# Pacing of the embedding gathers on the GpSimd queue with small spacer memsets

A Trainium2 kernel in raw Bass, reviewed for correctness before it was run.

## The reference

~~~python
import numpy as np
import jax
import jax.numpy as jnp
def _softmax(x, axis=-1):
    return jax.nn.softmax(x, axis=axis)
def _gelu(x):
    return jax.nn.gelu(x, approximate=True)
def _silu(x):
    return jax.nn.silu(x)
def _sigmoid(x):
    return jax.nn.sigmoid(x)
def _layernorm(x, axis=-1, eps=1e-05):
    m = jnp.mean(x, axis=axis, keepdims=True)
    v = jnp.var(x, axis=axis, keepdims=True)
    return (x - m) / jnp.sqrt(v + eps)
def _scatter_add(tgt, idx, src, axis=0):
    return tgt.at[idx].add(src)
def _segment_sum(src, seg, n):
    return jax.ops.segment_sum(src, seg, n)
kernel_name = 'mk_dlrm_tower_d1_rec_r8_d1bef4'
def setup_inputs(seed: int=0):
    np.random.seed(seed)
    _w = jnp.asarray
    def _rec_inputs():
        import jax
        import jax.numpy as jnp
        _tk = jax.random.key(seed)
        dense_ctx = jax.random.normal(jax.random.fold_in(_tk, 190), (2048, 16), jnp.float32)
        ids = jnp.stack([jax.random.randint(jax.random.fold_in(_tk, 200 + f), (2048,), 0, v, jnp.int32) for f, v in enumerate([1250, 1250, 125000, 125000, 1000, 1250, 1250, 1000, 1250, 1000, 1250, 12500, 1250, 12500, 1250, 125000, 1250, 1250, 1250, 1000, 125000, 12500, 125000, 12500, 1000, 1250])], axis=1)
        tbl_0 = 0.05 * jax.random.normal(jax.random.fold_in(_tk, 500 + 0), (1250, 32), jnp.float32)
        tbl_1 = 0.05 * jax.random.normal(jax.random.fold_in(_tk, 500 + 1), (1250, 32), jnp.float32)
        tbl_2 = 0.05 * jax.random.normal(jax.random.fold_in(_tk, 500 + 2), (125000, 32), jnp.float32)
        tbl_3 = 0.05 * jax.random.normal(jax.random.fold_in(_tk, 500 + 3), (125000, 32), jnp.float32)
        tbl_4 = 0.05 * jax.random.normal(jax.random.fold_in(_tk, 500 + 4), (1000, 32), jnp.float32)
        tbl_5 = 0.05 * jax.random.normal(jax.random.fold_in(_tk, 500 + 5), (1250, 32), jnp.float32)
        tbl_6 = 0.05 * jax.random.normal(jax.random.fold_in(_tk, 500 + 6), (1250, 32), jnp.float32)
        tbl_7 = 0.05 * jax.random.normal(jax.random.fold_in(_tk, 500 + 7), (1000, 32), jnp.float32)
        tbl_8 = 0.05 * jax.random.normal(jax.random.fold_in(_tk, 500 + 8), (1250, 32), jnp.float32)
        tbl_9 = 0.05 * jax.random.normal(jax.random.fold_in(_tk, 500 + 9), (1000, 32), jnp.float32)
        tbl_10 = 0.05 * jax.random.normal(jax.random.fold_in(_tk, 500 + 10), (1250, 32), jnp.float32)
        tbl_11 = 0.05 * jax.random.normal(jax.random.fold_in(_tk, 500 + 11), (12500, 32), jnp.float32)
        tbl_12 = 0.05 * jax.random.normal(jax.random.fold_in(_tk, 500 + 12), (1250, 32), jnp.float32)
        tbl_13 = 0.05 * jax.random.normal(jax.random.fold_in(_tk, 500 + 13), (12500, 32), jnp.float32)
        tbl_14 = 0.05 * jax.random.normal(jax.random.fold_in(_tk, 500 + 14), (1250, 32), jnp.float32)
        tbl_15 = 0.05 * jax.random.normal(jax.random.fold_in(_tk, 500 + 15), (125000, 32), jnp.float32)
        tbl_16 = 0.05 * jax.random.normal(jax.random.fold_in(_tk, 500 + 16), (1250, 32), jnp.float32)
        tbl_17 = 0.05 * jax.random.normal(jax.random.fold_in(_tk, 500 + 17), (1250, 32), jnp.float32)
        tbl_18 = 0.05 * jax.random.normal(jax.random.fold_in(_tk, 500 + 18), (1250, 32), jnp.float32)
        tbl_19 = 0.05 * jax.random.normal(jax.random.fold_in(_tk, 500 + 19), (1000, 32), jnp.float32)
        tbl_20 = 0.05 * jax.random.normal(jax.random.fold_in(_tk, 500 + 20), (125000, 32), jnp.float32)
        tbl_21 = 0.05 * jax.random.normal(jax.random.fold_in(_tk, 500 + 21), (12500, 32), jnp.float32)
        tbl_22 = 0.05 * jax.random.normal(jax.random.fold_in(_tk, 500 + 22), (125000, 32), jnp.float32)
        tbl_23 = 0.05 * jax.random.normal(jax.random.fold_in(_tk, 500 + 23), (12500, 32), jnp.float32)
        tbl_24 = 0.05 * jax.random.normal(jax.random.fold_in(_tk, 500 + 24), (1000, 32), jnp.float32)
        tbl_25 = 0.05 * jax.random.normal(jax.random.fold_in(_tk, 500 + 25), (1250, 32), jnp.float32)
        _rk = jax.random.fold_in(_tk, 7)
        W_top1 = 0.0606339 * jax.random.normal(jax.random.fold_in(_tk, 801), (272, 512), jnp.float32)
        W_top2 = 0.0441942 * jax.random.normal(jax.random.fold_in(_tk, 802), (512, 256), jnp.float32)
        W_top3 = 0.0625 * jax.random.normal(jax.random.fold_in(_tk, 803), (256, 1), jnp.float32)
        b_top1 = jnp.zeros((512,), jnp.float32)
        b_top2 = jnp.zeros((256,), jnp.float32)
        return (dense_ctx, ids, tbl_0, tbl_1, tbl_2, tbl_3, tbl_4, tbl_5, tbl_6, tbl_7, tbl_8, tbl_9, tbl_10, tbl_11, tbl_12, tbl_13, tbl_14, tbl_15, tbl_16, tbl_17, tbl_18, tbl_19, tbl_20, tbl_21, tbl_22, tbl_23, tbl_24, tbl_25, W_top1, b_top1, W_top2, b_top2, W_top3)
    dense_ctx, ids, tbl_0, tbl_1, tbl_2, tbl_3, tbl_4, tbl_5, tbl_6, tbl_7, tbl_8, tbl_9, tbl_10, tbl_11, tbl_12, tbl_13, tbl_14, tbl_15, tbl_16, tbl_17, tbl_18, tbl_19, tbl_20, tbl_21, tbl_22, tbl_23, tbl_24, tbl_25, W_top1, b_top1, W_top2, b_top2, W_top3 = _rec_inputs()
    def _L0_rec_setup():
        import jax, jax.numpy as jnp
        import numpy as np
        M_FIELDS = 26
        H1 = 128
        H2 = 128
        BATCH = 256
        EMB_K = 32
        def _cin_layer(x_prev, x0, W, b):
            return jnp.einsum('bik,bjk,hij->bhk', x_prev, x0, W) + b[None, :, None]
        key = jax.random.key(seed)
        k0, k1, k2, k3, k4 = jax.random.split(key, 5)
        inputs = jax.random.normal(k0, (BATCH, M_FIELDS, EMB_K), dtype=jnp.float32)
        W1 = jax.random.normal(k1, (H1, M_FIELDS, M_FIELDS), dtype=jnp.float32) * 0.05
        b1 = jax.random.normal(k2, (H1,), dtype=jnp.float32) * 0.05
        W2 = jax.random.normal(k3, (H2, H1, M_FIELDS), dtype=jnp.float32) * 0.05
        b2 = jax.random.normal(k4, (H2,), dtype=jnp.float32) * 0.05
        return {'inputs': inputs, 'W1': W1, 'b1': b1, 'W2': W2, 'b2': b2}
    _L0_rec_all = _L0_rec_setup()
    _L0_rec_in = {k: v for k, v in _L0_rec_all.items() if k in ('W1', 'b1', 'W2', 'b2')}
    del _L0_rec_all
    return {'dense_ctx': dense_ctx, 'ids': ids, 'tbl_0': tbl_0, 'tbl_1': tbl_1, 'tbl_2': tbl_2, 'tbl_3': tbl_3, 'tbl_4': tbl_4, 'tbl_5': tbl_5, 'tbl_6': tbl_6, 'tbl_7': tbl_7, 'tbl_8': tbl_8, 'tbl_9': tbl_9, 'tbl_10': tbl_10, 'tbl_11': tbl_11, 'tbl_12': tbl_12, 'tbl_13': tbl_13, 'tbl_14': tbl_14, 'tbl_15': tbl_15, 'tbl_16': tbl_16, 'tbl_17': tbl_17, 'tbl_18': tbl_18, 'tbl_19': tbl_19, 'tbl_20': tbl_20, 'tbl_21': tbl_21, 'tbl_22': tbl_22, 'tbl_23': tbl_23, 'tbl_24': tbl_24, 'tbl_25': tbl_25, 'W_top1': W_top1, 'b_top1': b_top1, 'W_top2': W_top2, 'b_top2': b_top2, 'W_top3': W_top3, 'L0_rec_W1': _L0_rec_in['W1'], 'L0_rec_b1': _L0_rec_in['b1'], 'L0_rec_W2': _L0_rec_in['W2'], 'L0_rec_b2': _L0_rec_in['b2']}
def reference(dense_ctx, ids, tbl_0, tbl_1, tbl_2, tbl_3, tbl_4, tbl_5, tbl_6, tbl_7, tbl_8, tbl_9, tbl_10, tbl_11, tbl_12, tbl_13, tbl_14, tbl_15, tbl_16, tbl_17, tbl_18, tbl_19, tbl_20, tbl_21, tbl_22, tbl_23, tbl_24, tbl_25, W_top1, b_top1, W_top2, b_top2, W_top3, L0_rec_W1, L0_rec_b1, L0_rec_W2, L0_rec_b2):
    import jax
    import jax.numpy as jnp
    def _L0_rec_ref(inputs, W1, b1, W2, b2):
        import jax, jax.numpy as jnp
        import numpy as np
        M_FIELDS = 26
        H1 = 128
        H2 = 128
        BATCH = 256
        EMB_K = 32
        def _cin_layer(x_prev, x0, W, b):
            return jnp.einsum('bik,bjk,hij->bhk', x_prev, x0, W) + b[None, :, None]
        x1 = _cin_layer(inputs, inputs, W1, b1)
        x2 = _cin_layer(x1, inputs, W2, b2)
        res = jnp.concatenate([x1, x2], axis=1)
        return jnp.sum(res, axis=-1)
    e = jnp.stack([tbl_0[ids[:, 0]], tbl_1[ids[:, 1]], tbl_2[ids[:, 2]], tbl_3[ids[:, 3]], tbl_4[ids[:, 4]], tbl_5[ids[:, 5]], tbl_6[ids[:, 6]], tbl_7[ids[:, 7]], tbl_8[ids[:, 8]], tbl_9[ids[:, 9]], tbl_10[ids[:, 10]], tbl_11[ids[:, 11]], tbl_12[ids[:, 12]], tbl_13[ids[:, 13]], tbl_14[ids[:, 14]], tbl_15[ids[:, 15]], tbl_16[ids[:, 16]], tbl_17[ids[:, 17]], tbl_18[ids[:, 18]], tbl_19[ids[:, 19]], tbl_20[ids[:, 20]], tbl_21[ids[:, 21]], tbl_22[ids[:, 22]], tbl_23[ids[:, 23]], tbl_24[ids[:, 24]], tbl_25[ids[:, 25]]], axis=1)
    z = _L0_rec_ref(e, L0_rec_W1, L0_rec_b1, L0_rec_W2, L0_rec_b2)
    z = z.reshape(z.shape[0], -1)
    h = jnp.concatenate([z, dense_ctx], axis=1)
    h = jnp.maximum(h @ W_top1 + b_top1, 0.0)
    h = jnp.maximum(h @ W_top2 + b_top2, 0.0)
    y = h @ W_top3
    return y
_drawn_inputs = setup_inputs
def setup_inputs(seed=0):
    import zlib
    import numpy as np
    out = dict(_drawn_inputs(seed))
    spreads = {'b_top1': (0.0, 2.0), 'b_top2': (0.0, 0.8)}
    factors = {'tbl_0': 8.0,
     'tbl_1': 8.0,
     'tbl_2': 8.0,
     'tbl_3': 8.0,
     'tbl_4': 8.0,
     'tbl_5': 8.0,
     'tbl_6': 8.0,
     'tbl_7': 8.0,
     'tbl_8': 8.0,
     'tbl_9': 8.0,
     'tbl_10': 8.0,
     'tbl_11': 8.0,
     'tbl_12': 8.0,
     'tbl_13': 8.0,
     'tbl_14': 8.0,
     'tbl_15': 8.0,
     'tbl_16': 8.0,
     'tbl_17': 8.0,
     'tbl_18': 8.0,
     'tbl_19': 8.0,
     'tbl_20': 8.0,
     'tbl_21': 7.662,
     'tbl_22': 8.0,
     'tbl_23': 8.0,
     'tbl_24': 8.0,
     'tbl_25': 8.0,
     'L0_rec_W1': 8.0,
     'L0_rec_W2': 4.091,
     'dense_ctx': 5.559}
    for name, (base, spread) in spreads.items():
        noise = np.random.default_rng([zlib.crc32(name.encode()), seed]).standard_normal(out[name].shape)
        drawn = base * np.exp(spread * noise) if base else spread * noise
        out[name] = jnp.asarray(drawn.astype(out[name].dtype))
    for name, factor in factors.items():
        out[name] = (out[name] * factor).astype(out[name].dtype)
    return out
~~~

## The kernel before

This version passed the check below.

Parts that the change does not touch are left out, as marked.

~~~python
from contextlib import ExitStack
import concourse.bass as bass
from concourse import mybir
fp32 = mybir.dt.float32
int32 = mybir.dt.int32
bf16 = mybir.dt.bfloat16
fp32r = mybir.dt.float32r
ALU = mybir.AluOpType
ACT = mybir.ActivationFunctionType
NP = 128
B, F, K = 2048, 26, 32
H = 128
ND = 16
N1, N2 = 512, 256
TILES = B // NP
Q = NP // K
GROUPS = NP // Q
HALF = GROUPS // 2
UNIT = 2
UNITS = GROUPS // UNIT
BANK = 512
HF = F // 2
def tri(r):
    return r * (r + 1) // 2
NPAIR = tri(HF)
CONST = NPAIR
FIELD0 = 96
ROWS = FIELD0 + HF
ONE = F
TS = F + 1
LOW = 64
UPPER = CONST + 1 - LOW
SMALL = 7
TALL = 10
P28, N28 = 0, HF - 1
NU_LAST, MU_SMALL, MU_TALL = 0, 1, 1 + SMALL
P1, N1S = P28 + N28, 4
CROSS = [(0, 4), (4, 7), (7, 10), (10, 13)]
ONE_UPPER = [(1, 3), (2, 3)]
NPACK = P1 + N1S
KP = 96 + UPPER
V_ONE, V_P1 = 0, 1
V_OTHER = V_P1 + N1S
V_OWN = V_OTHER + HF
V_P28 = V_OWN + HF - SMALL
NV = V_P28 + N28
PARTS = 3
SHORTS = 10
PER_BANK = 5
MARK_UNITS = (1, 4, 6, 8, 10, 12, 14, 15)
MARK_TERMS = (6, 12, 18, 24, 30)
def short_fields(rows):
    return sorted(range(F), key=lambda f: rows[f])[:SHORTS]
def build(nc, dense_ctx, ids, short_ids, tables, W_top1, b_top1, W_top2, b_top2, W_top3, W1, b1, W2, b2, out):
    ctx = ExitStack()
    with ctx:
        def sb(name, shape, dt=fp32):
            return ctx.enter_context(nc.sbuf_tensor(name, shape, dt))
        def sem(name):
            return ctx.enter_context(nc.semaphore(name))
        SHORT = short_fields([table.shape[0] for table in tables])
        short_rows_of = [tables[f].shape[0] for f in SHORT]
        SIZES = sorted(set(short_rows_of))
        CHUNK = max(n for n in range(1, NP + 1) if all(size % n == 0 for size in SIZES))
        CHUNKS = [size // CHUNK for size in SIZES]
        OF_SIZE = [[o for o in range(SHORTS) if short_rows_of[o] == size] for size in SIZES]
        FIRST_CHUNK = [sum(rows // CHUNK for rows in short_rows_of[:o]) for o in range(SHORTS + 1)]
        ALL_CHUNKS = FIRST_CHUNK[SHORTS]
        assert all(short_rows_of[o] <= short_rows_of[o + 1] for o in range(SHORTS - 1))
        BY_CHUNK = [min(o for o in range(SHORTS) if short_rows_of[o] > c * CHUNK) for c in range(CHUNKS[-1])]
        ONEHOT_AT = [sum(SHORTS - BY_CHUNK[d] for d in range(c)) for c in range(CHUNKS[-1] + 1)]
        BY_FIELD = sorted(SHORT)
        ROW_PARTS = [BY_FIELD[j:j + PER_BANK] for j in range(0, SHORTS, PER_BANK)]
        idx = sb("idx", [NP, TILES * F], int32)
        emb = [sb(f"emb{n}", [NP, F * K]) for n in range(2)]
        embT = [sb(f"embT{n}", [NP, GROUPS, F]) for n in range(2)]
        diag = sb("diag", [NP, GROUPS, Q, F + 1])
        PAIRS_SIZE, PACK_SIZE = 2 * HALF * 2 * ROWS, NPACK * NP
        work = sb("work", [NP, PAIRS_SIZE + PACK_SIZE])
        pairs = work[:, 0:PAIRS_SIZE].rearrange("p (n g c x) -> p n g c x", n=2, g=HALF, c=2)
        packs = work[:, PAIRS_SIZE:PAIRS_SIZE + PACK_SIZE].rearrange("p (s b) -> p s b", s=NPACK)
        t_area = sb("t_area", [NP, 2 * 2 * TS * NP])
        tsum = t_area[:, :].rearrange("p (n s b) -> p n s b", n=2, s=2 * TS)
        v = sb("v", [NP, NV, H])
        ident = sb("ident", [NP, NP])
        top1_hi, top1_lo = (sb(f"top1_{part}", [NP, 2, N1], fp32r) for part in ("hi", "lo"))
        top1d = sb("top1d", [3 * K, N1 + N2], fp32r)
        top2_hi, top2_lo = (sb(f"top2_{part}", [NP, N1 // NP, N2], fp32r) for part in ("hi", "lo"))
        top3 = sb("top3", [NP, N2])
        b2k = sb("b2k", [NP, 1])
        denseT = sb("denseT", [3 * K, B], fp32r)
        z_hi, z_lo = (sb(f"z_{part}", [NP, 2, 2, NP], fp32r) for part in ("hi", "lo"))
        h1_hi, h1_lo = (sb(f"h1_{part}", [NP, N1], fp32r) for part in ("hi", "lo"))
        y = sb("y", [NP, TILES])
        zero = sb("zero", [NP, 1])
        table_parts = sb("table_parts", [CHUNK, ALL_CHUNKS, PARTS, K], bf16)
        ids_all = sb("ids_all", [CHUNK, SHORTS, NP], int32)
        ids_left = sb("ids_left", [CHUNK, SHORTS, NP], bf16)
        onehot_area = sb("onehot", [NP, ALL_CHUNKS * NP], bf16)
        onehot = onehot_area[0:CHUNK, :].rearrange("p (j b) -> p j b", b=NP)
        first_row_int, first_row = sb("first_row_int", [NP, len(SIZES)], int32), sb("first_row", [NP, len(SIZES)])
        T_SIZE = 2 * TS * NP
        cut = [0, 0]
        def part_of_tsum(n, size):
            cut[n] += size
            assert cut[n] <= T_SIZE
            return t_area[:, n * T_SIZE + cut[n] - size:n * T_SIZE + cut[n]]
        w2raw = part_of_tsum(0, H * F).rearrange("p (i m) -> p i m", m=F)
        w1raw = part_of_tsum(0, F * F).rearrange("p (r c) -> p r c", c=F)
        MOVED = HF * F * HF
        moved = [area[:, 0:MOVED].rearrange("p (x y z) -> p x y z", x=HF, y=F) for area in (work, t_area)]
        assert MOVED <= PAIRS_SIZE and MOVED <= T_SIZE
        w2T = part_of_tsum(1, F * H).rearrange("p (m h) -> p m h", h=H)
        w1p = part_of_tsum(1, 2 * (NPAIR + 1)).rearrange("p (c x) -> p c x", c=2)
        w1s = [part_of_tsum(1, F * HF).rearrange("p (y z) -> p y z", y=F) for c in range(2)]
        onehot_words = onehot_area[:, :].bitcast(fp32)
        chunks_of = [len(of) * chunks for of, chunks in zip(OF_SIZE, CHUNKS)]
        table_at = [F * NPAIR + sum(chunks_of[:size]) * K for size in range(len(SIZES) + 1)]
        raw_tables = [onehot_words[0:CHUNK, lo:hi].rearrange("p (c k) -> p c k", k=K) for lo, hi in zip(table_at, table_at[1:])]
        assert len(SIZES) == 2 and table_at[-1] <= ALL_CHUNKS * NP // 2
        extra = [onehot_words[:, 0:F * NPAIR].rearrange("p (y x) -> p y x", y=F),
                 part_of_tsum(1, F * NPAIR).rearrange("p (y x) -> p y x", y=F)]
        dense_raw = part_of_tsum(1, TILES * ND).rearrange("p (t c) -> p t c", c=ND)
        dense = v[:, 0:TILES * 3 * K // H, :].rearrange("p s h -> p (s h)").rearrange("p (t c) -> p t c", c=3 * K)
        TOP_AT = TILES * 3 * K // H
        top_raw = v[0:3 * K, TOP_AT:TOP_AT + (N1 + N2) // H, :].rearrange("p s h -> p (s h)")
        assert TOP_AT + (N1 + N2) // H <= V_OWN
        top1_raw, top2_raw = (packs[:, 8 * n:8 * n + 8, :].rearrange("p s b -> p (s b)").rearrange("p (a x) -> p a x", a=a)
                              for n, a in enumerate((2, N1 // NP)))
        last_packs = work[:, 0:PACK_SIZE].rearrange("p (s b) -> p s b", s=NPACK)
        assert PACK_SIZE <= PAIRS_SIZE // 2
        last_h1_hi, last_h1_lo = (part[:, :, :, :].rearrange("p a n b -> p (a n b)") for part in (z_hi, z_lo))
        psum = ctx.enter_context(nc.psum_tensor("psum", [NP, 8, BANK], fp32))
        T_BANKS = 3
        z_ps = psum[:, 3, :]
        def h2_ps(t):
            return psum[:, 7 if isinstance(t, int) and t == TILES - 1 else 6, 0:N2]
        h1_ps = psum[:, 4:6, :].rearrange("p c (a n b) -> p (c a) n b", n=2, b=NP)
        def h1_parts(t):
            if isinstance(t, int) and t == TILES - 1:
                return last_h1_hi, last_h1_lo
            return h1_hi[:, :], h1_lo[:, :]
        def rows_ps(part):
            return psum[:, 7 - part, 0:PER_BANK * PARTS * K]
        w1_in, w2_in, b1_in, b2_in = sem("w1_in"), sem("w2_in"), sem("b1_in"), sem("b2_in")
        dense_in, top_in, top3_in = sem("dense_in"), sem("top_in"), sem("top3_in")
        idx_in = sem("idx_in")
        gathered = [[sem(f"gathered{n}_{c}") for c in range(2)] for n in range(2)]
        short_in = [sem(f"short_in{n}") for n in range(2)]
        ids_in = sem("ids_in")
        rows_known = sem("rows_known")
        left_ready = sem("left_ready")
        onehot_ready = sem("onehot_ready")
        rows_full, rows_ready = sem("rows_full"), sem("rows_ready")
        ident_zero, ident_ready = sem("ident_zero"), sem("ident_ready")
        zero_ready, diag_zero = sem("zero_ready"), sem("diag_zero")
        v_zero = sem("v_zero")
        top_zero = sem("top_zero")
        dense_ready = sem("dense_ready")
        dve_own = sem("dve_own")
        sym_ready = sem("sym_ready")
        prep_full = sem("prep_full")
        prep_out = sem("prep_out")
        extra_ready = sem("extra_ready")
        consts_ready = sem("consts_ready")
        embT_ready, diag_ready = sem("embT_ready"), sem("diag_ready")
        pairs_ready = sem("pairs_ready")
        pieces_out, packs_ready = sem("pieces_out"), sem("packs_ready")
        last_packs_zero = sem("last_packs_zero")
        t_full, t_out = sem("t_full"), sem("t_out")
        progress = sem("progress")
        z_full, z_out = sem("z_full"), sem("z_out")
        h1_full, h1_out = sem("h1_full"), sem("h1_out")
        top1_in, top1_ready = sem("top1_in"), sem("top1_ready")
        top2_in, top2_ready = sem("top2_in"), sem("top2_ready")
        z_lo_ready, h1_lo_ready = sem("z_lo_ready"), sem("h1_lo_ready")
        h2_full, y_ready = sem("h2_full"), sem("y_ready")
        stored = sem("stored")
        def rows_in(i, n, c):
            later = sum(f // HF == c for f in range(F) if f not in SHORT)
            return 16 * (later * i + (HF if n == 0 else later))
        w2T_jobs = [range(m, min(m + 4, F)) for m in range(0, F, 4)]
        v_jobs = [([("one", c, 0, CONST + 1 - c) for c in range(2)],
                   [(c, 1, 0, LOW, LOW * c, V_ONE) for c in range(2)]
                   + [(c, 1, LOW, CONST + 1 - c, 32 * ONE_UPPER[c][0], V_P1 + ONE_UPPER[c][1]) for c in range(2)])]
        for j, (lo, hi) in enumerate(CROSS):
            v_jobs.append(([("cross", 0, nu, HF) for nu in range(lo, hi)], [(0, hi - lo, 0, HF, 32 * j, V_P1)]))
        JOBS_W1 = len(v_jobs)
        for c in range(2):
            for lo in range(0, HF, 4):
                hi = min(lo + 4, HF)
                at = (32 * 2 * c, V_P28 + lo) if lo < N28 else (32 * (2 * c + 1), V_P28 + NU_LAST)
                v_jobs.append(([("other", c, nu, CONST + 1) for nu in range(lo, hi)],
                               [(0, hi - lo, 0, LOW, LOW * c, V_OTHER + lo), (0, hi - lo, LOW, CONST + 1, *at)]))
            for lo in range(0, HF, 4):
                moves = []
                for mu in range(lo, min(lo + 4, HF)):
                    rows = tri(mu + 1)
                    if mu < SMALL:
                        moves.append((mu - lo, 1, 0, rows, 32 * (2 * c + 1), V_P28 + MU_SMALL + mu))
                        continue
                    moves.append((mu - lo, 1, 0, min(rows, LOW), LOW * c, V_OWN + mu - SMALL))
                    if mu >= TALL:
                        moves.append((mu - lo, 1, LOW, rows, 32 * (2 * c + 1), V_P28 + MU_TALL + mu - TALL))
                v_jobs.append(([("own", c, mu, tri(mu + 1)) for mu in range(lo, min(lo + 4, HF))], moves))
        DENSE_JOBS = TILES * NP // BANK
        AFTER_W2T = DENSE_JOBS + len(w2T_jobs)
        AFTER_MOVED = AFTER_W2T + F
        AFTER_V0 = AFTER_MOVED + (JOBS_W1 + len(v_jobs)) // 2
        AFTER_V1 = AFTER_V0 + (len(v_jobs) - JOBS_W1) // 4
        PREPS = AFTER_MOVED + len(v_jobs)
        def prep_bank(n):
            return psum[:, 4 + n % 4, :]
        def marks_in(t):
            rows, layer, cross = t + 1 >= 1, t >= 3, t != 1
            return len(MARK_UNITS) + 2 * rows + layer + len(MARK_TERMS) * cross
        block = ctx.enter_context(nc.Block())
        @block.sync
        def _(eng):
            def load_ids_all(t):
                src = short_ids[:, bass.ts(t, NP)].rearrange("(o j) b -> o j b", o=1)
                eng.dma_start(ids_all[:, :, :], src.broadcast_to([CHUNK, SHORTS, NP])).then_inc(ids_in, 16)
            by_quadrant = ids.rearrange("(g q t) f -> q g (t f)", g=GROUPS, q=Q)
            for q in range(Q):
                eng.dma_start(idx[K * q:K * q + K, :], by_quadrant[q]).then_inc(idx_in, 16)
            eng.dma_start(dense_raw.rearrange("p t c -> p (t c)"), dense_ctx.rearrange("(p t) c -> p (t c)", p=NP))\
                .then_inc(dense_in, 16)
            eng.dma_start(w1raw.rearrange("p r c -> p (r c)"), W1.rearrange("h r c -> h (r c)")).then_inc(w1_in, 16)
            eng.dma_start(w2raw.rearrange("p i m -> p (i m)"), W2.rearrange("h i m -> h (i m)")).then_inc(w2_in, 16)
            eng.wait_ge(top_zero, 1)
            for at in (0, K, 2 * K):
                eng.dma_start(top_raw[at:at + ND, 0:N1], W_top1[2 * H:2 * H + ND, :]).then_inc(top_in, 16)
                eng.dma_start(top_raw[at + ND:at + ND + 1, N1:N1 + N2], b_top2.rearrange("(o n) -> o n", o=1)).then_inc(top_in, 16)
                eng.dma_start(top_raw[at + ND:at + ND + 1, 0:N1], b_top1.rearrange("(o n) -> o n", o=1)).then_inc(top_in, 16)
            for c in range(2):
                eng.dma_start(w1p[:, c, NPAIR:NPAIR + 1], b1.rearrange("(h o) -> h o", o=1)).then_inc(b1_in, 16)
            eng.dma_start(b2k[:, :], b2.rearrange("(h o) -> h o", o=1)).then_inc(b2_in, 16)
            for size, of in enumerate(OF_SIZE):
                for j, o in enumerate(of):
                    n = CHUNKS[size]
                    eng.dma_start(raw_tables[size][:, j * n:(j + 1) * n, :].rearrange("p c k -> p (c k)"),
                                  tables[SHORT[o]].rearrange("(p c) k -> p (c k)", c=n)).then_inc(short_in[size], 16)
            eng.dma_start(top1_raw, W_top1[0:2 * H, :].rearrange("(a p) n -> p a n", p=NP)).then_inc(top1_in, 16)
            eng.dma_start(top2_raw, W_top2.rearrange("(a p) n -> p a n", p=NP)).then_inc(top2_in, 16)
            load_ids_all(1)
            eng.dma_start(top3[:, :], W_top3.rearrange("n o -> o n").broadcast_to([NP, N2])).then_inc(top3_in, 16)
            for t in range(2, TILES):
                eng.wait_ge(left_ready, t - 1)
                load_ids_all(t)
            eng.wait_ge(y_ready, TILES)
            eng.dma_start(out.rearrange("(p t) o -> p (t o)", p=NP), y[:, :]).then_inc(stored, 16)
            eng.wait_ge(stored, 16)
        LOADS_TOP = 9
        @block.gpsimd
        def _(eng):
            eng.memset(ident[:, :], 0.0).then_inc(ident_zero, 1)
            eng.wait_ge(ident_zero, 1)
            eng.affine_select(out=ident[:, :], in_=ident[:, :], compare_op=ALU.not_equal, fill=1.0, base=0,
                              pattern=[[-1, NP]], channel_multiplier=1).then_inc(ident_ready, 1)
            for size, n in enumerate(CHUNKS):
                eng.iota(first_row_int[:, size:size + 1], pattern=[[0, 1]], base=0, channel_multiplier=n).then_inc(rows_known, 1)
            def gather(t, paced_by, marks):
                n = t % 2
                fields = [f for f in range(F) if f not in SHORT or isinstance(t, int) and t == 0]
                for j, f in enumerate(fields):
                    mark = marks(j)
                    if mark > 0 and (j == 0 or mark > marks(j - 1)):
                        eng.wait_ge(paced_by, mark)
                        eng.nop(nofuse=True)
                    eng.indirect_dma_start(
                        emb[n][:, f * K:(f + 1) * K], None, tables[f],
                        bass.IndirectOffsetOnAxis(ap=idx[:, t * F + f:t * F + f + 1], axis=0),
                    ).then_inc(gathered[n][f // HF], 16)
            eng.wait_ge(idx_in, 16 * Q)
            eng.nop(nofuse=True)
            gather(0, prep_full, lambda j: 0)
            gather(1, prep_full, lambda j: AFTER_W2T + HF + 2 * j)
            done = 0
            for t in range(2, TILES):
                eng.wait_ge(embT_ready, 2 * (t - 1))
                marked = marks_in(t - 2)
                gather(t, progress, lambda j: done + min(j + 1, marked))
                done += marked
            eng.wait_ge(t_full, UNITS * (TILES - 1) + UNITS // 2)
            eng.memset(last_packs[:, :, :], 0.0).then_inc(last_packs_zero, 1)
        @block.vector
        def _(eng):
            own = 0
            nc.vector.memset(zero[:, :], 0.0).then_inc(zero_ready, 1)
            nc.vector.memset(top_raw[:, :], 0.0).then_inc(top_zero, 1)
            nc.vector.memset(dense, 1.0).then_inc(dve_own, 1)
            own += 1
            eng.wait_ge(dve_own, own)
            whole = dense[:, :, 2 * K:3 * K]
            eng.wait_ge(dense_in, 16)
            nc.vector.tensor_copy(dense[:, :, 2 * K:2 * K + ND], dense_raw).then_inc(dve_own, 1)
            own += 1
            eng.wait_ge(dve_own, own)
            nc.vector.tensor_copy(dense[:, :, 0:K].bitcast(fp32r), whole)
            nc.vector.tensor_copy(dense[:, :, K:2 * K].bitcast(fp32r), whole).then_inc(dve_own, 1)
            own += 1
            eng.wait_ge(dve_own, own)
            nc.vector.tensor_tensor(whole, whole, dense[:, :, 0:K], ALU.subtract).then_inc(dense_ready, 1)
            eng.wait_ge(w1_in, 16)
            diagonal = w1raw.rearrange("p r c -> p (r c)")[:, 0:F * F:F + 1]
            nc.vector.tensor_scalar(diagonal, diagonal, 0.5, None, ALU.mult).then_inc(dve_own, 1)
            own += 1
            eng.wait_ge(dve_own, own)
            w1t = w1raw.rearrange("p r c -> p c r")
            for c in range(2):
                mine = slice(HF * c, HF * c + HF)
                for o in range(2):
                    rows = slice(HF * (c ^ o), HF * (c ^ o) + HF)
                    nc.vector.tensor_tensor(w1s[c][:, HF * o:HF * o + HF, :], w1raw[:, rows, mine],
                                            w1t[:, rows, mine], ALU.add)
                for r in range(HF):
                    rows, cols = HF * c + r, slice(HF * c, HF * c + r + 1)
                    last = nc.vector.tensor_tensor(w1p[:, c, tri(r):tri(r) + r + 1], w1raw[:, rows, cols],
                                                   w1t[:, rows, cols], ALU.add)
            last.then_inc(sym_ready, 1)
            eng.wait_ge(diag_zero, 1)
            for q in range(Q):
                part = slice(K * q, K * q + K)
                nc.vector.memset(diag[part, :, q, ONE], 1.0)
            def make_onehot(t):
                eng.wait_ge(ids_in, 16 * t)
                for size, of in enumerate(OF_SIZE):
                    mine = slice(of[0], of[-1] + 1)
                    last = nc.vector.tensor_scalar(ids_left[:, mine, :], ids_all[:, mine, :],
                                                   first_row[0:CHUNK, size:size + 1], None, ALU.subtract)
                last.then_inc(left_ready, 1)
                eng.wait_ge(left_ready, t)
                for c in range(CHUNKS[-1]):
                    last = nc.vector.tensor_scalar(onehot[:, ONEHOT_AT[c]:ONEHOT_AT[c + 1], :], ids_left[:, BY_CHUNK[c]:SHORTS, :],
                                                   float(c), None, ALU.is_equal)
                last.then_inc(onehot_ready, 1)
            def make_rows(t, n):
                for part, fields in enumerate(ROW_PARTS):
                    eng.wait_ge(rows_full, 2 * (t - 1) + part + 1)
                    of_field = rows_ps(part).rearrange("p (j a k) -> p j k a", a=PARTS, k=K)
                    runs = [j for j, f in enumerate(fields) if j == 0 or fields[j - 1] != f - 1] + [PER_BANK]
                    for lo, hi in zip(runs, runs[1:]):
                        last = nc.vector.tensor_reduce(
                            emb[n][:, fields[lo] * K:(fields[lo] + hi - lo) * K].rearrange("p (j k) -> p j k", k=K),
                            of_field[:, lo:hi], mybir.AxisListType.X, ALU.add)
                last.then_inc(rows_ready, 1)
            eng.wait_ge(rows_known, len(SIZES))
            nc.vector.tensor_copy(first_row[:, :], first_row_int[:, :])
            def split_tables(size, own):
                raw, of = raw_tables[size], OF_SIZE[size]
                eng.wait_ge(short_in[size], 16 * len(of))
                mine = slice(FIRST_CHUNK[of[0]], FIRST_CHUNK[of[-1] + 1])
                for part in range(PARTS):
                    nc.vector.tensor_copy(table_parts[:, mine, part, :], raw).then_inc(dve_own, 1)
                    own += 1
                    eng.wait_ge(dve_own, own)
                    if part + 1 < PARTS:
                        nc.vector.tensor_tensor(raw, raw, table_parts[:, mine, part, :], ALU.subtract).then_inc(dve_own, 1)
                        own += 1
                        eng.wait_ge(dve_own, own)
                return own
            eng.wait_ge(top_in, 16 * LOADS_TOP)
            nc.vector.tensor_copy(top1d[:, :], top_raw[:, :]).then_inc(dve_own, 1)
            own += 1
            eng.wait_ge(dve_own, own)
            nc.vector.tensor_tensor(top1d[K:2 * K, :], top_raw[K:2 * K, :], top1d[K:2 * K, :].bitcast(fp32), ALU.subtract)
            eng.wait_ge(prep_full, DENSE_JOBS)
            nc.vector.memset(v[:, V_P1:V_P1 + N1S, :], 0.0)
            eng.wait_ge(b2_in, 16)
            nc.vector.tensor_scalar(b2k[:, :], b2k[:, :], float(K), None, ALU.mult).then_inc(consts_ready, 1)
            own = split_tables(0, own)
            for c in range(2):
                eng.wait_ge(prep_out, AFTER_W2T + HF * (c + 1))
                for x in range(HF):
                    halves = moved[c][:, x, x:F, x]
                    last = nc.vector.tensor_scalar(halves, halves, 0.5, None, ALU.mult)
                last.then_inc(dve_own, 1)
                own += 1
                eng.wait_ge(dve_own, own)
                by_x = moved[c].rearrange("p x y z -> p y z x")
                for r in range(HF):
                    at = tri(r)
                    nc.vector.memset(extra[c][:, r, at + r:at + r + 1], 0.0)
                    last = nc.vector.tensor_tensor(extra[c][:, r + 1:F, at:at + r + 1], moved[c][:, r, r + 1:F, 0:r + 1],
                                                   by_x[:, r + 1:F, r, 0:r + 1], ALU.add)
                    if r:
                        last = nc.vector.tensor_copy(extra[c][:, r, at:at + r], by_x[:, r, r, 0:r])
                last.then_inc(extra_ready, 1)
            eng.wait_ge(extra_ready, 2)
            nc.vector.memset(pairs[:, :, :, 0, CONST:FIELD0], 1.0)
            nc.vector.memset(pairs[:, :, :, 1, CONST:ROWS], 1.0)
            eng.wait_ge(top1_in, 16)
            nc.vector.tensor_copy(top1_hi[:, :, :], top1_raw).then_inc(dve_own, 1)
            own += 1
            eng.wait_ge(dve_own, own)
            nc.vector.tensor_tensor(top1_lo[:, :, :], top1_raw, top1_hi[:, :, :].bitcast(fp32), ALU.subtract)\
                .then_inc(top1_ready, 1)
            eng.wait_ge(top2_in, 16)
            nc.vector.tensor_copy(top2_hi[:, :, :], top2_raw).then_inc(dve_own, 1)
            own += 1
            eng.wait_ge(dve_own, own)
            nc.vector.tensor_tensor(top2_lo[:, :, :], top2_raw, top2_hi[:, :, :].bitcast(fp32), ALU.subtract)\
                .then_inc(top2_ready, 1)
            eng.wait_ge(top1_ready, 1)
            eng.wait_ge(top2_ready, 1)
            nc.vector.memset(packs[:, :, :], 0.0).then_inc(dve_own, 1)
            own += 1
            eng.wait_ge(dve_own, own)
            def pack(t, n):
                into = packs
                if isinstance(t, int) and t == TILES - 1:
                    into = last_packs
                    eng.wait_ge(last_packs_zero, 1)
                elif not (isinstance(t, int) and t < 1):
                    eng.wait_ge(z_full, t)
                eng.wait_ge(t_out, UNITS * t + UNITS)
                for c in range(2):
                    first, second = 32 * 2 * c, 32 * (2 * c + 1)
                    own_at, other_at = c * TS + c * HF, c * TS + (1 - c) * HF
                    upper = slice(LOW, LOW + UPPER)
                    nc.vector.tensor_copy(into[first:first + UPPER, P28:P28 + N28, :],
                                          tsum[upper, n, other_at:other_at + N28, :])
                    nc.vector.tensor_copy(into[second:second + UPPER, P28 + NU_LAST, :],
                                          tsum[upper, n, other_at + N28, :])
                    nc.vector.tensor_copy(into[second:second + tri(SMALL), P28 + MU_SMALL:P28 + MU_SMALL + SMALL, :],
                                          tsum[0:tri(SMALL), n, own_at:own_at + SMALL, :])
                    nc.vector.tensor_copy(into[second:second + UPPER, P28 + MU_TALL:P28 + MU_TALL + HF - TALL, :],
                                          tsum[upper, n, own_at + TALL:own_at + HF, :])
                    quadrant, slot = ONE_UPPER[c]
                    nc.vector.tensor_copy(into[32 * quadrant:32 * quadrant + UPPER, P1 + slot, :],
                                          tsum[upper, n, c * TS + ONE, :])
                for j, (lo, hi) in enumerate(CROSS):
                    last = nc.vector.tensor_copy(into[32 * j:32 * j + HF, P1:P1 + hi - lo, :],
                                                 tsum[FIELD0:ROWS, n, HF + lo:HF + hi, :])
                last.then_inc(pieces_out, 1)
                eng.wait_ge(pieces_out, t + 1)
                for dst, src, count in ((HF, TS, HF), (SMALL, TS + HF + SMALL, HF - SMALL), (ONE, TS + ONE, 1)):
                    last = nc.vector.tensor_copy(tsum[LOW:2 * LOW, n, dst:dst + count, :],
                                                 tsum[0:LOW, n, src:src + count, :])
                last.then_inc(packs_ready, 1)
# ... lines 441 to 480 left out
            def tile(t, i, n):
# ... lines 482 to 484 left out
                known = isinstance(t, int)
                make_pairs(t, n, (lambda: make_onehot(t + 1)) if not known or t + 1 < TILES else None)
                if not known or t >= 2:
                    z_low(t - 2, n)
                if not known or t >= 4:
                    make_y(t - 4)
                if not known or t >= 2:
                    pack(t - 1, 1 - n)
                if not known or t >= 3:
                    h1_low(t - 3, 1 - n)
            transposes(0, 0, 0)
# ... lines 496 to 519 left out
        def _(eng):
# ... lines 521 to 528 left out
            for n, ms in enumerate(w2T_jobs, DENSE_JOBS):
                eng.wait_ge(prep_full, n + 1)
                nc.scalar.copy(w2T[:, ms[0]:ms[-1] + 1, :].rearrange("p m h -> p (m h)"),
                               prep_bank(n)[:, 0:len(ms) * H]).then_inc(prep_out, 1)
            for x in range(F):
                n = AFTER_W2T + x
# ... lines 535 to 581 left out
            def step(t, i, n):
                known = isinstance(t, int)
                if not known or t < TILES:
                    for u in range(UNITS // 2):
                        unit_out(t, n, u)
                if not known or 3 <= t < TILES:
                    h1_move(t - 3, i - 2 + n, 1 - n)
                if not known or t < TILES:
                    for u in range(UNITS // 2, UNITS):
                        unit_out(t, n, u)
                if known and t == 0:
                    v_out(AFTER_V1, PREPS)
                if not known or t < TILES - 1:
                    for half in range(2):
                        fill_diag(t + 1, 1 - n, half)
                if known and t == TILES - 1:
                    h1_move(t - 2, i - 1, 1)
                if not known or t >= 1:
                    z_move(t - 1, i - 1 + n, 1 - n)
            eng.wait_ge(consts_ready, 1)
# ... lines 602 to 616 left out
        def _(eng):
# ... lines 618 to 662 left out
            def t_units(t, n, half):
                eng.wait_ge(pairs_ready, 2 * t + half + 1)
                eng.wait_ge(diag_ready, 2 * t + half + 1)
                for u in range(half * UNITS // 2, (half + 1) * UNITS // 2):
                    if not isinstance(t, int) or 1 <= t < TILES - 1:
                        for part, at in enumerate((9, 13) if isinstance(t, int) and t == 1 else (3, 9)):
                            if u == at:
# ... lines 670 to 673 left out
                    for j in range(UNIT):
# ... lines 675 to 681 left out
                        if j == 0 and u in MARK_UNITS:
                            last.then_inc(progress, 1)
                    last.then_inc(t_full, 1)
            def cin(t, n):
# ... lines 686 to 692 left out
                for a, (s, src, slot, rows) in enumerate(terms):
                    nc.tensor.matmul(z_ps[:, 0:NP], v[0:rows, s, :], src[0:rows, slot, :],
                                     start=(a == 0), stop=(a == len(terms) - 1))
                terms = [(V_OTHER + nu, moments, HF + nu, 2 * LOW) for nu in range(HF)]
                terms += [(V_OWN + mu - SMALL, moments, mu, 2 * LOW) for mu in range(SMALL, HF)]
                terms += [(V_P28 + a, packed, P28 + a, KP) for a in range(N28)]
                for a, (s, src, slot, rows) in enumerate(terms):
                    last = nc.tensor.matmul(z_ps[:, NP:2 * NP], v[0:rows, s, :], src[0:rows, slot, :],
                                            start=(a == 0), stop=(a == len(terms) - 1))
                    if a + 1 + N1S in MARK_TERMS:
                        last.then_inc(progress, 1)
                last.then_inc(z_full, 1)
            def short_rows(t, part):
# ... lines 706 to 712 left out
                for j, f in enumerate(ROW_PARTS[part]):
                    o = SHORT.index(f)
                    chunks = short_rows_of[o] // CHUNK
                    for c in range(chunks):
# ... lines 717 to 720 left out
                        if j == PER_BANK - 1 and c == chunks - 2:
                            last.then_inc(progress, 1)
                last.then_inc(rows_full, 1)
            def layer1(i):
# ... lines 725 to 740 left out
            def layer2(t, n):
# ... lines 742 to 753 left out
                for h1, top2 in ((hi, top2_hi), (hi, top2_lo), (lo, top2_hi)):
                    if h1 is lo:
                        eng.wait_ge(h1_lo_ready, t + 1)
                    for s in range(N1 // NP):
                        last = nc.tensor.matmul(dst, h1[:, s * NP:(s + 1) * NP], top2[:, s, :], start=False,
                                                stop=(h1 is lo and s == N1 // NP - 1))
                        if h1 is lo and s == N1 // NP - 2:
                            last.then_inc(progress, 1)
                last.then_inc(h2_full, 1)
            def step(t, i, n):
                known = isinstance(t, int)
                if not known or t < TILES:
                    t_units(t, n, 0)
                if n == 1 and (not known or t >= 3):
                    layer1(i - 1)
                if not known or t < TILES:
                    t_units(t, n, 1)
                if not known or 3 <= t < TILES:
                    layer2(t - 3, 1 - n)
                if not known or t >= 2:
                    cin(t - 1, 1 - n)
            eng.wait_ge(consts_ready, 1)
# ... lines 776 to 794 left out
def kernel(**inputs):
# ... lines 796 to 800 left out
    def dram(name):
        a = np.ascontiguousarray(inputs[name])
        arrays[f"in_{name}"] = a
        return nc.dram_tensor(f"in_{name}", a.shape, mybir.dt.from_np(a.dtype), kind="ExternalInput").ap()
    out = nc.dram_tensor("out_y", (B, 1), fp32, kind="ExternalOutput").ap()
# ... lines 806 to 814 left out
~~~

## The change

The GpSimd stream issues the embedding-row gathers, and the change spreads them out in time. Behind each gather, except the first eight of tile 0, it runs two short memsets into a small scratch tensor `rest`. It waits for each memset on a new semaphore `rested` before going on. The gathers, their indices and their existing pacing against `prep_full` and `progress` stay as they were.

~~~diff
--- before.py
+++ after.py
@@ -48,8 +48,9 @@
 SHORTS = 10
 PER_BANK = 5
 MARK_UNITS = (1, 4, 6, 8, 10, 12, 14, 15)
 MARK_TERMS = (6, 12, 18, 24, 30)
+REST, RESTS, EARLY = 64, 2, 8
 def short_fields(rows):
     return sorted(range(F), key=lambda f: rows[f])[:SHORTS]
 def build(nc, dense_ctx, ids, short_ids, tables, W_top1, b_top1, W_top2, b_top2, W_top3, W1, b1, W2, b2, out):
     ctx = ExitStack()
@@ -97,8 +98,9 @@
         ids_all = sb("ids_all", [CHUNK, SHORTS, NP], int32)
         ids_left = sb("ids_left", [CHUNK, SHORTS, NP], bf16)
         onehot_area = sb("onehot", [NP, ALL_CHUNKS * NP], bf16)
         onehot = onehot_area[0:CHUNK, :].rearrange("p (j b) -> p j b", b=NP)
+        rest = sb("rest", [1, REST])
         first_row_int, first_row = sb("first_row_int", [NP, len(SIZES)], int32), sb("first_row", [NP, len(SIZES)])
         T_SIZE = 2 * TS * NP
         cut = [0, 0]
         def part_of_tsum(n, size):
@@ -167,9 +169,9 @@
         pairs_ready = sem("pairs_ready")
         pieces_out, packs_ready = sem("pieces_out"), sem("packs_ready")
         last_packs_zero = sem("last_packs_zero")
         t_full, t_out = sem("t_full"), sem("t_out")
-        progress = sem("progress")
+        progress, rested = sem("progress"), sem("rested")
         z_full, z_out = sem("z_full"), sem("z_out")
         h1_full, h1_out = sem("h1_full"), sem("h1_out")
         top1_in, top1_ready = sem("top1_in"), sem("top1_ready")
         top2_in, top2_ready = sem("top2_in"), sem("top2_ready")
@@ -258,8 +260,9 @@
             eng.affine_select(out=ident[:, :], in_=ident[:, :], compare_op=ALU.not_equal, fill=1.0, base=0,
                               pattern=[[-1, NP]], channel_multiplier=1).then_inc(ident_ready, 1)
             for size, n in enumerate(CHUNKS):
                 eng.iota(first_row_int[:, size:size + 1], pattern=[[0, 1]], base=0, channel_multiplier=n).then_inc(rows_known, 1)
+            rests = []
             def gather(t, paced_by, marks):
                 n = t % 2
                 fields = [f for f in range(F) if f not in SHORT or isinstance(t, int) and t == 0]
                 for j, f in enumerate(fields):
@@ -270,8 +273,14 @@
                     eng.indirect_dma_start(
                         emb[n][:, f * K:(f + 1) * K], None, tables[f],
                         bass.IndirectOffsetOnAxis(ap=idx[:, t * F + f:t * F + f + 1], axis=0),
                     ).then_inc(gathered[n][f // HF], 16)
+                    behind = (t > 0 or j >= EARLY) * RESTS
+                    for _ in range(behind):
+                        taken = len(rests)
+                        eng.memset(rest[:, :], 0.0).then_inc(rested, 1)
+                        rests.append(t)
+                        eng.wait_ge(rested, taken + 1)
             eng.wait_ge(idx_in, 16 * Q)
             eng.nop(nofuse=True)
             gather(0, prep_full, lambda j: 0)
             gather(1, prep_full, lambda j: AFTER_W2T + HF + 2 * j)
~~~

## The check

The check is the build for the chip, then a run in the instruction-level simulator with its race detector on. The run must end, and the outputs must be finite and agree with the reference within bounds. The ways it can end:

A. it passes
B. a data race: two accesses to the same memory (SBUF, PSUM or DRAM) that nothing orders, a PSUM bank conflict among them
C. a semaphore race: a wait that different increments can meet, or an increment or clear that is not ordered with a wait and can change what the wait sees
D. deadlock or hang: instructions wait on each other for ever, whether the build finds the cycle, the simulator stops, or the run times out
E. NaN or inf turns up in an output or on the way
F. wrong values: finite, but they differ from the reference by more than the check allows
G. a read of memory that was never written or still holds another tile's data, or an access out of bounds
H. the build refuses the kernel: no space, an operand or instruction that the hardware rules do not allow, or a check of the builder such as low-precision accumulation
I. the chip stops the program with an error

## The review, before the run

The change touches one engine stream (GpSimd), one new tensor (`rest`, one partition of 64 fp32) and one new semaphore (`rested`). No other engine names any of them in the lines shown.

**SBUF space (least trusted).** The kernel is already very full. Per partition the large pieces are:
- `t_area` 55296, `work` 36096 and `onehot` 23040 bytes;
- `v` 18432, `table_parts` 17280 and `diag` 13824 bytes;
- the split top weights at 8192 each for `top1` and `top2`, and `denseT` 8192;
- `emb` and `embT` at 6656 each.

With the smaller tensors the old total is about 224088 bytes of the 229376 active on trn2. The Trainium skill's SBUF page reserves 16 KiB for DMA descriptors by default, which this kernel could not have afforded. The passing version must therefore have shrunk that reserve in lines not shown. About 5.2 KB is left for reserve plus slack, and `rest` needs 256 bytes. A reserve of 4096 or less still leaves room; only one just under the remainder would make the build refuse.

**Increments against waits on `rested`.**
- TILES is 16. Tile 0 gathers all 26 fields, and `(t > 0 or j >= EARLY) * RESTS` gives 18 × 2 = 36 memsets.
- Tiles 1 to 15 gather the 16 fields outside SHORT, so 15 × 16 × 2 = 480.
- The total is 516. Each memset adds 1, and `taken = len(rests)` is read before the append, so the waits run 1, 2, …, 516 in step.
- Every wait follows its own memset, and no later increment can be issued before it passes. No other increment can meet it.
- The top value 516 is below values already in use: `gathered[1][1]` reaches 16 × 11 × 8 = 1408.

**Race on `rest`.** Every memset rewrites the same bytes. `eng.wait_ge(rested, taken + 1)` stands between each pair, so write-after-write is ordered explicitly. Nothing reads `rest`, so no uninitialised read can come from it.

**Wait directly in front of a gather.** The old code always put `eng.nop(nofuse=True)` between a wait and an indirect DMA. Now the last `rested` wait can stand directly before the next `indirect_dma_start`, for example from j = 8 to j = 9 of tile 0. If that wait is carried by the DMA instruction, it protects no data of the DMA. The index load is still covered by `eng.wait_ge(idx_in, 16 * Q)` plus its nop. Reuse of `emb[n]` is still covered by `embT_ready` and the marked wait plus nop. The sync queue already places waits directly before `dma_start`. What remains is a small chance that the builder or the detector treats an indirect DMA differently.

**Deadlock.** A rest depends only on a GpSimd memset, so it adds no edge from another engine. The marks on `prep_full` are unchanged: the largest is AFTER_W2T + 13 + 30 = AFTER_MOVED + 17, below PREPS = AFTER_MOVED + 21. The `progress` marks and the closing wait on `t_full` are unchanged too. GpSimd runs later, and consumers wait for exact gather counts through `rows_in`, so delay is harmless.

**Python scope.** In this block t is always a Python int (0, 1 and `range(2, TILES)`), so `t > 0` and the bool product are plain integers. `rests` is appended to and never rebound inside `gather`. The loop variable `_` is local there. `rest` is bound once at `build` level in the visible code.

**Semaphores in total.** About 55 named ones become 56, far from 256.

**Operand rules.** A GpSimd memset of fp32 in SBUF at partition 0 is legal, and PSUM is not touched. Port contention with VectorE can cost time but changes no value.

**Numerics.** No arithmetic, index, dtype or destination of a gather changes, so outputs should equal those of the passing version.

Chances: A 86%, B 3%, C 2%, D 2%, E 0.5%, F 1%, G 0.5%, H 4%, I 1%.

Forecast: A

## The result

The version passed the check. It also gave the right result on a Trainium2 chip.

## An earlier try

An earlier version of this change failed with a data race:

~~~text
RaceCondition: Single-core race (core 0)
WRITE(rest) without proper synchronization with prior op WRITE(rest) which is Pool instruction #19, but this WRITE is only synchronized with Pool instructions through #5.
Prior Instruction I-155 :  PL Memset out=[dt.float32@rest_set:[[64, 1], [1, 64]]] mode=Const constant=0 
Current Instruction I-156 :  PL Memset out=[dt.float32@rest_set:[[64, 1], [1, 64]]] mode=Const constant=0 
~~~

From that version to this one:

~~~diff
--- before.py
+++ after.py
@@ -43,19 +43,19 @@
 V_OTHER = V_P1 + N1S
 V_OWN = V_OTHER + HF
 V_P28 = V_OWN + HF - SMALL
 NV = V_P28 + N28
 PARTS = 3
 SHORTS = 10
 PER_BANK = 5
 MARK_UNITS = (1, 4, 6, 8, 10, 12, 14, 15)
 MARK_TERMS = (6, 12, 18, 24, 30)
-REST, EARLY = 64, 8
+REST, RESTS, EARLY = 64, 2, 8
 def short_fields(rows):
     return sorted(range(F), key=lambda f: rows[f])[:SHORTS]
 def build(nc, dense_ctx, ids, short_ids, tables, W_top1, b_top1, W_top2, b_top2, W_top3, W1, b1, W2, b2, out):
     ctx = ExitStack()
     with ctx:
         def sb(name, shape, dt=fp32):
             return ctx.enter_context(nc.sbuf_tensor(name, shape, dt))
         def sem(name):
             return ctx.enter_context(nc.semaphore(name))
@@ -164,19 +164,19 @@
         prep_full = sem("prep_full")
         prep_out = sem("prep_out")
         extra_ready = sem("extra_ready")
         consts_ready = sem("consts_ready")
         embT_ready, diag_ready = sem("embT_ready"), sem("diag_ready")
         pairs_ready = sem("pairs_ready")
         pieces_out, packs_ready = sem("pieces_out"), sem("packs_ready")
         last_packs_zero = sem("last_packs_zero")
         t_full, t_out = sem("t_full"), sem("t_out")
-        progress = sem("progress")
+        progress, rested = sem("progress"), sem("rested")
         z_full, z_out = sem("z_full"), sem("z_out")
         h1_full, h1_out = sem("h1_full"), sem("h1_out")
         top1_in, top1_ready = sem("top1_in"), sem("top1_ready")
         top2_in, top2_ready = sem("top2_in"), sem("top2_ready")
         z_lo_ready, h1_lo_ready = sem("z_lo_ready"), sem("h1_lo_ready")
         h2_full, y_ready = sem("h2_full"), sem("y_ready")
         stored = sem("stored")
         def rows_in(i, n, c):
             later = sum(f // HF == c for f in range(F) if f not in SHORT)
@@ -255,33 +255,37 @@
         LOADS_TOP = 9
         @block.gpsimd
         def _(eng):
             eng.memset(ident[:, :], 0.0).then_inc(ident_zero, 1)
             eng.wait_ge(ident_zero, 1)
             eng.affine_select(out=ident[:, :], in_=ident[:, :], compare_op=ALU.not_equal, fill=1.0, base=0,
                               pattern=[[-1, NP]], channel_multiplier=1).then_inc(ident_ready, 1)
             for size, n in enumerate(CHUNKS):
                 eng.iota(first_row_int[:, size:size + 1], pattern=[[0, 1]], base=0, channel_multiplier=n).then_inc(rows_known, 1)
+            rests = []
             def gather(t, paced_by, marks):
                 n = t % 2
                 fields = [f for f in range(F) if f not in SHORT or isinstance(t, int) and t == 0]
                 for j, f in enumerate(fields):
                     mark = marks(j)
                     if mark > 0 and (j == 0 or mark > marks(j - 1)):
                         eng.wait_ge(paced_by, mark)
                         eng.nop(nofuse=True)
                     eng.indirect_dma_start(
                         emb[n][:, f * K:(f + 1) * K], None, tables[f],
                         bass.IndirectOffsetOnAxis(ap=idx[:, t * F + f:t * F + f + 1], axis=0),
                     ).then_inc(gathered[n][f // HF], 16)
-                    if not (isinstance(t, int) and t == 0 and j < EARLY):
-                        for _ in range(4):
-                            eng.memset(rest[:, :], 0.0)
+                    behind = (t > 0 or j >= EARLY) * RESTS
+                    for _ in range(behind):
+                        taken = len(rests)
+                        eng.memset(rest[:, :], 0.0).then_inc(rested, 1)
+                        rests.append(t)
+                        eng.wait_ge(rested, taken + 1)
             eng.wait_ge(idx_in, 16 * Q)
             eng.nop(nofuse=True)
             gather(0, prep_full, lambda j: 0)
             gather(1, prep_full, lambda j: AFTER_W2T + HF + 2 * j)
             done = 0
             for t in range(2, TILES):
                 eng.wait_ge(embT_ready, 2 * (t - 1))
                 marked = marks_in(t - 2)
                 gather(t, progress, lambda j: done + min(j + 1, marked))
~~~

## Which parts matter

Each of these was run through the same check:

- the change without its part at lines 274 to 274 (from `eng.wait_ge(idx_in, 16 * Q)`) of the kernel before: passed the check

## Why

The change adds one scratch tensor, `rest`, and one engine writes it 516 times. That repeated write is the main risk, and the earlier try decides it.

**Write after write on `rest`.** The earlier try ran `for _ in range(4):` around `eng.memset(rest[:, :], 0.0)` with no semaphore. The race detector reported "WRITE(rest) without proper synchronization with prior op WRITE(rest)" between two Pool memsets, with synchronization only through instruction #5. So the check does not accept program order on the GpSimd queue as ordering, even for two identical writes of zero to the same bytes.

The passing version makes each memset raise a semaphore, `.then_inc(rested, 1)`, and follows it with `eng.wait_ge(rested, taken + 1)`. The next memset, in the same loop or behind the next gather, is issued after that wait.

**Exactness of the wait.**
- Tile 0 rests behind j = 8 to 25: 18 × 2 = 36.
- Tiles 1 to 15 each gather 16 fields: 15 × 16 × 2 = 480. The total is 516.
- `taken = len(rests)` is read before `rests.append(t)`, so the targets are 1 to 516, each equal to the increments issued so far. At most one increment is outstanding, so a different increment cannot meet a wait.

A target of `taken` would ask for no more than the earlier memsets' increments and would leave each memset unordered with the next. A target of `taken + 2` would hang the queue on its first rest. A single wait after the inner loop would leave its two memsets unordered. None of these three was run.

**Waits directly in front of a gather.** The marks supply a wait and a nop only where they rise. They do not rise:
- in tile 0, j = 9 to 25, where the marks stay at 0;
- in tile 2 at j = 15, because `marks_in(0)` is 15;
- in tile 3, j = 10 to 15, because `marks_in(1)` is 10;
- in tile 4 at j = 15, because `marks_in(2)` is 15.

In those places the last `rested` wait directly precedes `indirect_dma_start`. It protects none of the gather's data, and the check accepted it. The index load stays covered by `eng.wait_ge(idx_in, 16 * Q)`. Reuse of `emb[n]` keeps its `embT_ready` wait.

**Deadlock.** In code order each memset precedes its own wait on the same queue, so the rest depends on no other engine. Consumers wait for gather counts through `gathered`, and a later gather still delivers them.

**Space.** `rest` costs 256 bytes per partition. The earlier try already declared it and got as far as the race detector, so it fits.

**The run with a part left out.** Read as removing the lines added ahead of `eng.wait_ge(idx_in, 16 * Q)`, that run issued no memset on `rest`, and it passed. It shows that the correct result does not need the rests. It says nothing about their ordering.

**Not settled.** The fix also cut the rests per gather from four to two. Two memsets without the wait were not run. In code they would still be two unordered writes of the same bytes. Whether the rests pace the gathers usefully is not shown.

## On a chip

This version also gave the right result on a Trainium2 chip, so correctness there rests on a run. The Trainium skill's GPSIMD page says consecutive Pool instructions do not order different Q7 cores. `rest` lies in one partition, which belongs to one core, so whether the unsynchronised earlier try would go wrong on a chip is not shown, nor is any timing.

## The review in hindsight

The forecast of A was right. The deciding step was "`eng.wait_ge(rested, taken + 1)` stands between each pair, so write-after-write is ordered explicitly", together with the count of 516 increments against waits 1 to 516. The earlier try supports that step: with neither the increment nor the wait, and with four memsets behind a gather, the race detector stopped the run.

The review did not add that two memsets on the GpSimd queue would fail this check if the wait were missing. Its forecast did not need that.

The largest remaining doubt, 4% on a refused build, included space, which the review trusted least: its estimate left about 5.2 KB for the reserve and slack, against 256 bytes for `rest`. The build settled it. The doubt about a wait directly before an indirect DMA was fairly raised with a real place, j = 8 to j = 9 of tile 0, and the run closed it.

## What to carry to other kernels

When filler instructions are added to pace a queue, treat their scratch buffer as real memory: two GpSimd memsets of the same bytes with no wait between them failed this check, although nothing reads the buffer. Give each filler its own increment and, before the next filler, wait for exactly the number issued so far. Count from the code that every increment has its wait, across all trips and across the calls that share the counter.
